# A change to a kernel

A Trainium2 kernel in raw Bass. Each change is traced through the code before it is run; then its result is given, and at the end why.

## The inputs

From the reference program:

~~~python
kernel_name = 'mk_xattn_ffn_d4_seqx_r8_99d41a'
~~~

The reference program's inputs, by name, type and shape:

~~~text
x: float32 [64, 64, 128]
ctx_1024: float32 [64, 64, 128]
mask_BxS2_bk0: bool [64, 64]
L0_xattn_Wq: float32 [128, 8]
L0_xattn_bq: float32 [8]
L0_xattn_Wout: float32 [128, 128]
L0_xattn_bout: float32 [128]
L0_ffn_Wr: float32 [128, 8]
L0_ffn_W1: float32 [8, 128, 512]
L0_ffn_W2: float32 [8, 512, 128]
L1_xattn_ifgate_w: float32 [16, 384]
L1_xattn_ifgate_b: float32 [16]
L1_xattn_outnorm_w: float32 [128]
L1_ffn_router_w: float32 [8, 128]
L1_ffn_router_b: float32 [8]
L1_ffn_lang_w: float32 [4, 128]
L1_ffn_lang_b: float32 [4]
L1_ffn_w1: float32 [8, 128, 512]
L1_ffn_b1: float32 [8, 512]
L1_ffn_w2: float32 [8, 512, 128]
L1_ffn_b2: float32 [8, 128]
L2_xattn_Wq: float32 [128, 128]
L2_xattn_bq: float32 [128]
L2_xattn_Wk: float32 [128, 128]
L2_xattn_bk: float32 [128]
L2_xattn_Wv: float32 [128, 128]
L2_xattn_bv: float32 [128]
L2_xattn_Wo: float32 [128, 128]
L2_xattn_bo: float32 [128]
L2_ffn_gate_w: float32 [16, 128]
L2_ffn_Wg: float32 [16, 512, 128]
L2_ffn_Wu: float32 [16, 512, 128]
L2_ffn_Wd: float32 [16, 128, 512]
L2_ffn_Sg: float32 [256, 128]
L2_ffn_Su: float32 [256, 128]
L2_ffn_Sd: float32 [128, 256]
L3_xattn_q_w: float32 [128, 128]
L3_xattn_q_b: float32 [128]
L3_xattn_kv_w: float32 [128, 256]
L3_xattn_kv_b: float32 [256]
L3_xattn_proj_w: float32 [128, 128]
L3_xattn_proj_b: float32 [128]
L3_ffn_rw1: float32 [128, 512]
L3_ffn_rb1: float32 [512]
L3_ffn_rw2: float32 [512, 8]
L3_ffn_rb2: float32 [8]
L3_ffn_W1: float32 [8, 128, 512]
L3_ffn_b1: float32 [8, 512]
L3_ffn_W2: float32 [8, 512, 128]
L3_ffn_b2: float32 [8, 128]
~~~

## The kernel

This version passes the check below. Parts that the changes do not touch are left out, as marked.

~~~python
from contextlib import ExitStack
import concourse.bass as bass
from concourse import mybir
STAGES = 8
ALU = mybir.AluOpType
ACT = mybir.ActivationFunctionType
F32 = mybir.dt.float32
I32 = mybir.dt.int32
U8 = mybir.dt.uint8
BF16 = mybir.dt.bfloat16
AX = mybir.AxisListType
P = 128
B, S, D = 64, 64, 128
T = B * S
NT = T // P
CH = 512
NC = T // CH
TPC = CH // P
FF = 512
# ... lines 20 to 24 left out
SEG_RING = 16
CODE0 = 63
XROW = 144
GROW = D + 2
class Kernel:
    def __init__(self, nc, ctx, dram):
# ... lines 31 to 37 left out
        self.ident = self.sb("ident", [P, P])
        self.spare = self.sb("spare", [1, 1])
        self.ones = self.sb("ones", [P, P])
        self.psum = ctx.enter_context(nc.psum_tensor("psum", [P, 8 * CH], F32))
        self.bank = [self.psum[:, i * CH:(i + 1) * CH] for i in range(8)]
    def sb(self, name, shape, dt=F32):
        return self.ctx.enter_context(self.nc.sbuf_tensor(name, shape, dt))
    def sem(self, name):
        self.sems.append(self.nc.alloc_semaphore(name=name))
        return self.sems[-1]
# ... lines 48 to 58 left out
        self.eng, self.sem, self.n = eng, sem, 0
# ... lines 60 to 67 left out
def load_inputs(k):
# ... lines 69 to 72 left out
    k.zeros = k.sb("zeros", [P, XROW])
# ... lines 74 to 78 left out
    with nc.Block() as block:
# ... lines 80 to 100 left out
        def _(pool):
            nc.gpsimd.memset(k.zeros[:], 0.0).then_inc(filled, 1)
            nc.gpsimd.memset(k.ones[:], 1.0)
            nc.gpsimd.memset(k.ident[:], 0.0).then_inc(filled, 1)
# ... lines 105 to 115 left out
class Weights:
# ... lines 117 to 120 left out
    def sb(self, name, shape, dt=F32):
        return self.st.enter_context(self.k.nc.sbuf_tensor(f"{self.tag}_{name}", shape, dt))
# ... lines 123 to 207 left out
class ContextOfMasked:
# ... lines 209 to 221 left out
    def tensor_first(self, pe):
        k, w, nc = self.k, self.w, self.k.nc
        pe.wait_ge(w.loaded, w.TOTAL)
        nc.tensor.transpose(k.bank[6][:, 0:P], w.w[:, 2, :], k.ident[:]).then_inc(self.wv_turned, 1)
# ... lines 226 to 253 left out
    def scalar_first(self, act):
# ... lines 255 to 258 left out
        nc.scalar.copy(w.wv_turned[:], k.bank[6][:, 0:P]).then_inc(self.wv_copied, 1)
        for c in range(self.EARLY):
            self.copy_key(act, c)
    def scalar_rest(self, act):
        k, w, nc = self.k, self.w, self.k.nc
        act.wait_ge(self.wvo_done, 1)
        nc.scalar.copy(w.wvo[:], k.bank[6][:, P:2 * P]).then_inc(self.wvo_copied, 1)
# ... lines 266 to 268 left out
        for c in range(NC):
            act.wait_ge(self.v_done, c + 1)
            nc.scalar.copy(flat(w.vo[:, c * TPC:(c + 1) * TPC, :]), k.bank[4 + c % 2][:]).then_inc(self.v_out, 1)
        act.wait_ge(self.row_made, 3)
        nc.scalar.copy(w.row[:], w.row_f[:]).then_inc(self.row_cast, 1)
# ... lines 274 to 282 left out
class ChoiceWeights(Weights):
    TOTAL, NX, W, SS = 64, 16, 32, 2
# ... lines 285 to 298 left out
class HeadsWeights(Weights):
    TOTAL, PARITIES, COLS = 144, 2, 9
    VW = PARITIES * COLS
    VB = 8 * VW
# ... lines 303 to 322 left out
class ContextOfHeads:
# ... lines 324 to 347 left out
    def scalar_clear(self, act, c):
        zeros = self.k.zeros[:, 0:self.w.VB].rearrange("p (o c w) -> p o c w", o=1, w=self.w.VW)
        self.k.nc.scalar.copy(self.w.vb[:, self.sequences(c)], zeros.broadcast_to((P, self.BC, 8, self.w.VW))).then_inc(self.cleared, 1)
# ... lines 351 to 372 left out
class RouterWeights(Weights):
    TOTAL, W = 64, 32
# ... lines 375 to 387 left out
def layer_norm(k, n, w):
# ... lines 389 to 394 left out
    with ExitStack() as st:
# ... lines 396 to 401 left out
        with nc.Block() as block:
            @block.vector
            def _(dve):
# ... lines 405 to 426 left out
                def copy(g):
                    dve.wait_ge(turned, g + 1)
                    nc.vector.tensor_copy(k.xnT[:, g * CH:(g + 1) * CH], k.bank[g][:]).then_inc(copied["dve"], 1)
# ... lines 430 to 460 left out
            def _(act):
# ... lines 462 to 464 left out
                def copy(g):
                    act.wait_ge(turned, g + 1)
                    nc.scalar.copy(k.xnT[:, g * CH:(g + 1) * CH], k.bank[g][:]).then_inc(copied["act"], 1)
# ... lines 468 to 476 left out
def autocorrelation_attention(k, weights):
    nc = k.nc
    DH, TOP, W = 8, 11, 32
# ... lines 480 to 482 left out
    with ExitStack() as st:
        def sb(name, shape, dt=F32):
            return st.enter_context(nc.sbuf_tensor(f"a0_{name}", shape, dt))
        def sem(name):
            return k.sem(f"a0_{name}")
# ... lines 488 to 506 left out
        with nc.Block() as block:
            @block.sync
            def _(sp):
# ... lines 510 to 512 left out
                sp.dma_start(skew[:], bass.AP(d_gram.tensor, 0, [[P + 1, S], [1, S]])).then_inc(sk, 16)
# ... lines 514 to 516 left out
                sp.dma_start(circ[:], bass.AP(d_w.tensor, 0, [[P - 1, S], [1, S]])).then_inc(ci, 16)
# ... lines 518 to 573 left out
            def _(act):
# ... lines 575 to 579 left out
                nc.scalar.copy(v[:].rearrange("m (c f) -> m c f", c=4),
                               k.psum[0:S, 0:4 * CH].rearrange("m (c f) -> m c f", c=4)[:, :, 0:P]).then_inc(vc, 1)
# ... lines 582 to 584 left out
                nc.scalar.copy(wroll[:].rearrange("m e n -> m (e n)"), k.bank[7][0:S, 0:2 * D]).then_inc(wrc, 1)
                act.wait_ge(yd, 1)
                nc.scalar.copy(y[:].rearrange("p t n -> p (t n)"), k.bank[4][:, 0:2 * D]).then_inc(yc, 1)
                k.load_root_table()
            @block.vector
            def _(dve):
# ... lines 591 to 614 left out
                for g in range(NC):
                    dve.wait_ge(om, g + 1)
                    xs = flat(k.x[:, g * TPC:(g + 1) * TPC, :])
                    nc.vector.tensor_tensor(xs, k.bank[g % 4][:], xs, ALU.add).then_inc(xa, 1)
                    dve.wait_ge(xa, g + 1)
                    for t in range(TPC):
                        tile_stats(k, g * TPC + t)
# ... lines 622 to 666 left out
def bc(ap, shape, axis):
    names = list("abcd"[:len(ap.shape)])
    if axis == len(names):
        src = " ".join(names[:-1]) + f" ({names[-1]} o)"
    else:
        src = " ".join(names[:axis]) + f" (o {names[axis]}) " + " ".join(names[axis + 1:])
    out = names[:axis] + ["o"] + names[axis:]
    return ap.rearrange(f"{src} -> {' '.join(out)}", o=1).broadcast_to(shape)
# ... lines 675 to 680 left out
def route(k, st, m, weights, beside=None):
    nc, tag = k.nc, m.tag
    def sb(name, shape, dt=F32):
        return st.enter_context(nc.sbuf_tensor(f"{tag}_{name}", shape, dt))
    SH = (P, NT, NE)
    GR = 8
    N, W = m.parts, 32
# ... lines 688 to 693 left out
    m.src = sb("src", [P, m.cols], I32) if m.choices == 2 else m.dst
    m.expert, m.code = sb("expert", [1, N], I32), sb("code", [1, N], I32)
    m.mine = sb("mine", [P, N])
    with ExitStack() as tmp:
        def tb(name, shape, dt=F32):
            return tmp.enter_context(nc.sbuf_tensor(f"{tag}_{name}", shape, dt))
# ... lines 700 to 706 left out
        begun, below = tb("begun", [P, 4, N]), tb("below", [P, N])
        tile_f, tile_no = tb("tile_f", [1, N]), tb("tile_no", [1, 2, N], I32)
        slot, sloti, sloti2 = tb("slot", [P, 2, NT]), tb("sloti", [P, 2, NT], I32), tb("sloti2", [P, 2, NT], I32)
# ... lines 710 to 727 left out
        with nc.Block() as block:
            @block.sync
            def _(sp):
                for dst, src in weights:
                    sp.dma_start(dst, src).then_inc(wl, 16)
# ... lines 733 to 735 left out
            def _(dve):
                step = Steps(dve, steps)
                TT, TS, RED = nc.vector.tensor_tensor, nc.vector.tensor_scalar, nc.vector.tensor_reduce
                def pick(src, best, onehot):
                    step(RED(best, src, AX.X, ALU.max))
                    step(TT(t1[:], src, bc(best, SH, 2), ALU.is_equal))
# ... lines 742 to 787 left out
                for c, hot in enumerate((oh1, oh2)[:m.choices]):
                    step(TT(t1[:], hot[:], slotv[:].rearrange("p e j -> p j e"), ALU.mult))
                    step(RED(slot[:, c, :], t1[:], AX.X, ALU.add))
                n = m.choices
                step(nc.vector.tensor_copy(sloti[:, 0:n], slot[:, 0:n]))
# ... lines 793 to 799 left out
                def begin_parts():
                    dve.wait_ge(rows_turned, 2)
                    late_step(nc.vector.tensor_copy(part_cols[:].rearrange("p a b -> p (a b)"), k.bank[7][:, 0:2 * P]))
                    TS(begun[:], k.part_no[:, :, 0:N], part_cols[:, 0, 0:1], None, ALU.is_ge).then_inc(parts_begun, 1)
                def finish_parts():
                    dve.wait_ge(parts_found, 1)
                    expert, upto, off_at, from_ = [k.bank[7][:, b * N:(b + 1) * N] for b in (0, 2, 3, 1)]
                    TT(m.mine[:], k.slot_at[:, 0:N], from_, ALU.is_ge).then_inc(late, 1)
                    TT(below[:], k.slot_at[:, 0:N], upto, ALU.is_lt).then_inc(late, 1)
                    TT(tile_f[:], k.iota_f[0:1, 0:N], off_at[0:1], ALU.subtract).then_inc(late, 1)
# ... lines 810 to 836 left out
                if m.choices == 2:
                    late_step(TS(choice_i[:], ti[:], 1, None, ALU.bitwise_and))
                    TS(m.src[:], m.dst[:], 1, None, ALU.arith_shift_right)
# ... lines 840 to 861 left out
            def _(pe):
# ... lines 863 to 871 left out
                for i in range(2):
                    nc.tensor.transpose(k.bank[7][:, i * P:(i + 1) * P], part_rows[:, i, :], k.ident[:]).then_inc(rows_turned, 1)
                for g in range(NG):
# ... lines 875 to 878 left out
                                                start=at == 0, stop=at == NT * m.choices - 1)
                    last.then_inc(one_used, 1)
                    if g == TURN + 1:
                        pe.wait_ge(parts_begun, 1)
                        nc.tensor.matmul(k.bank[7][:, 0:4 * N], part_cols[:, 1, :], flat(begun[:]), start=True, stop=True).then_inc(parts_found, 1)
                    if g == NG - 2 and m.b1 is not None:
                        pe.wait_ge(wl, 16 * len(weights))
                        nc.tensor.transpose(k.bank[0][:, 0:NE * HS], m.b1_rows[:], k.ident[0:NE * HS, 0:NE * HS]).then_inc(b1_turned, 1)
                if beside is not None:
                    beside.tensor_last(pe)
def count_any(m):
    return 13
def experts(k, m, out=None):
    nc, tag = k.nc, m.tag
    M, N = m.packed, m.parts
    RX, RY, RT = 28, SEG_RING, 4
    LATE = NE - 1
    BH, BY = (k.bank[4], k.bank[5]), (k.bank[6], k.bank[7])
    with ExitStack() as st:
        def sb(name, shape, dt=F32):
            return st.enter_context(nc.sbuf_tensor(f"{tag}_{name}", shape, dt))
        xs = sb("xs", [P, RX, GROW])
        slot_gate, part_gate = sb("slot_gate", [P, RY]), sb("part_gate", [P, RT])
        xsT = sb("xsT", [P, RT, P])
        w1e = sb("w1e", [P, RT, FF])
        hpre = sb("hpre", [P, 2, HS, P]) if m.b1 is not None else None
        hT = sb("hT", [P, RT, HS, P])
        y = sb("y", [P, RY, D])
        y_sum = sb("y_sum", [P, RT, D]) if m.b2 is not None else None
        gathered = [k.sem(f"{tag}_gathered{u}") for u in range(RX)]
        scattered = [k.sem(f"{tag}_scattered{u}") for u in range(RY)]
        x_turned, x_copied, w_copied, up, biased, activated, down, y_ready, gate_kept, y_summed, y_cleared, part_gated = [k.sem(f"{tag}_{s}") for s in (
            "x_turned", "x_copied", "w_copied", "up_done", "biased", "activated", "down_done", "y_ready", "gate_kept", "y_summed",
            "y_cleared", "part_gated")]
        up_read = activated if m.b1 is None else biased
        PARTS, TP = 4, NT // 4
        back = [k.sem(f"{tag}_y_back{q}") for q in range(PARTS)]
        second, whole, pool_added, stored = [k.sem(f"{tag}_{s}") for s in ("second_added", "first_added", "first_added_by_pool", "out_stored")]
        QUARTER = TP * m.choices * D
        results = [(m.w1, m.w2)[q // 2][:, q % 2 * QUARTER:(q % 2 + 1) * QUARTER].rearrange("p (j c d) -> p j c d", j=TP, c=m.choices)
                   for q in range(PARTS)]
        def tiles(q):
            return slice(q * TP, (q + 1) * TP)
        def code_of(eng, n):
            code = eng.value_load(m.code[0:1, n:n + 1], min_val=0, max_val=(NE - 1) * FF + RY - 1)
            return eng.snap(code & ((NE - 1) * FF)), eng.snap(code & (RY - 1))
        def last_part(t):
            return min(t + LATE, N - 1)
        def landed(eng, sems, t):
            eng.wait_ge(sems[t % len(sems)], 16 * (t // len(sems) + 1))
        def add(eng, c, q):
            eng.wait_ge(back[q], 16)
            return eng.tensor_tensor(k.x[:, tiles(q), :], results[q][:, :, c, :], k.x[:, tiles(q), :], ALU.add)
        def wait_whole(eng, q):
            eng.wait_ge((whole, pool_added)[q % 2], q // 2 + 1)
        with nc.Block() as block:
            @block.sync
            def _(sp):
                sp.wait_ge(w_copied, N)
                for u in range(RY):
                    sp.wait_ge(scattered[u], 16 * len(range(u, M, RY)))
                rows = k.d_y[0:m.choices * T, :].rearrange("(p j c) d -> p j c d", j=NT, c=m.choices)
                for q in range(PARTS):
                    sp.dma_start(results[q], rows[:, tiles(q)]).then_inc(back[q], 16)
                if out is not None:
                    for q in range(PARTS):
                        wait_whole(sp, q)
                        sp.dma_start(out[:, tiles(q), :], k.x[:, tiles(q), :]).then_inc(stored, 16)
                    sp.wait_ge(stored, 16 * PARTS)
            @block.gpsimd
            def _(pool):
                def gather(t):
                    nc.gpsimd.indirect_dma_start(xs[:, t % RX, :], None, k.d_xn,
                                                 bass.IndirectOffsetOnAxis(m.src[:, t:t + 1], 0)).then_inc(gathered[t % RX], 16)
                def scatter(t):
                    nc.gpsimd.indirect_dma_start(k.d_y, bass.IndirectOffsetOnAxis(m.dst[:, t:t + 1], 0),
                                                 y[:, t % RY, :], None).then_inc(scattered[t % RY], 16)
                for t in range(RX):
                    gather(t)
                for t in range(M):
                    if t + RX < M:
                        pool.wait_ge(x_turned, t + 1)
                        pool.wait_ge(gate_kept, t + 1)
                        gather(t + RX)
                    pool.wait_ge(y_ready, last_part(t) + 1)
                    scatter(t)
                nc.gpsimd.drain()
                for q in range(1, PARTS, 2):
                    if m.choices == 2:
                        pool.wait_ge(second, q + 1)
                    add(nc.gpsimd, 0, q).then_inc(pool_added, 1)
            @block.tensor
# ... lines 971 to 982 stand in the diff
                    pe.wait_ge(x_copied, n + 1)
                    wait(pe, up_read, n - 1)
                    for s in range(HS):
                        last = nc.tensor.matmul(BH[n % 2][:, s * P:(s + 1) * P], w1e[:, u, s * P:(s + 1) * P],
                                                xsT[:, u, :], start=True, stop=True)
                    last.then_inc(up, 1)
                def down_proj(n, e):
                    pe.wait_ge(activated, n + 1)
                    wait(pe, y_ready, n - 1)
                    for s in range(HS):
                        last = nc.tensor.matmul(BY[n % 2][:, 0:D], hT[:, n % RT, s, :], m.w2[:, bass.ds(e + s * D, D)],
# ... lines 994 to 1014 stand in the diff
                    nc.scalar.copy(w1e[:, n % RT, :], m.w1[:, bass.ds(codes.pop(n), FF)]).then_inc(w_copied, 1)
                def activate(n):
                    wait(act, down, n - RT + 1)
                    if m.b1 is None:
                        act.wait_ge(up, n + 1)
                        src = BH[n % 2][:]
                    else:
# ... lines 1022 to 1038 stand in the diff
            @block.vector
            def _(dve):
                codes = {}
                def bias(n):
                    dve.wait_ge(up, n + 1)
                    wait(dve, activated, n - 1)
                    nc.vector.tensor_tensor(hpre[:, n % 2], BH[n % 2][:].rearrange("p (s t) -> p s t", s=HS),
                                            bc(m.b1[:, bass.ds(codes[n][0] >> 7, HS)], (P, HS, P), 2), ALU.add).then_inc(biased, 1)
                def keep_gate(t):
                    landed(dve, gathered, t)
                    wait(dve, part_gated, last_part(t - RY) + 1 if t >= RY else 0)
                    row, at = xs[:, t % RX], slot_gate[:, t % RY:t % RY + 1]
                    if m.choices == 1:
                        nc.vector.tensor_scalar(at, row[:, D:D + 1], 1.0, None, ALU.mult).then_inc(gate_kept, 1)
                    else:
                        nc.vector.scalar_tensor_tensor(out=at, in0=row[:, D + 1:D + 2], scalar=m.second[:, t:t + 1],
                                                       in1=row[:, D:D + 1], op0=ALU.mult, op1=ALU.add).then_inc(gate_kept, 1)
                def gate_part(n):
                    dve.wait_ge(gate_kept, min(n, M - 1) + 1)
                    wait(dve, y_ready, n - RT + 1)
                    nc.vector.tensor_tensor(part_gate[:, n % RT:n % RT + 1], slot_gate[:, bass.ds(codes[n][1], 1)], m.mine[:, n:n + 1],
                                            ALU.mult).then_inc(part_gated, 1)
                def clear_y(t):
                    if t >= RY:
                        landed(dve, scattered, t - RY)
                    nc.vector.memset(y[:, t % RY, :], 0.0).then_inc(y_cleared, 1)
                def add_part(n):
                    e, slot = codes.pop(n)
                    dve.wait_ge(down, n + 1)
                    src = BY[n % 2][:, 0:D]
                    if m.b2 is not None:
                        wait(dve, y_ready, n - RT + 1)
                        nc.vector.tensor_tensor(y_sum[:, n % RT, :], src, m.b2[:, bass.ds(e >> 2, D)], ALU.add).then_inc(y_summed, 1)
                        dve.wait_ge(y_summed, n + 1)
                        src = y_sum[:, n % RT, :]
                    dve.wait_ge(part_gated, n + 1)
                    dve.wait_ge(y_cleared, min(n, M - 1) + 1)
                    wait(dve, y_ready, n)
                    rows = y[:, bass.ds(slot, 1), :].rearrange("p o d -> p (o d)")
                    nc.vector.scalar_tensor_tensor(out=rows, in0=src, scalar=part_gate[:, n % RT:n % RT + 1], in1=rows,
# ... lines 1079 to 1091 stand in the diff
                    if n + 3 < N:
                        codes[n + 3] = code_of(dve, n + 3)
                    if n + 3 < M:
                        keep_gate(n + 3)
                    if RY <= n < M:
                        clear_y(n)
                    gate_part(n)
                    add_part(n)
                def measure(q):
                    wait_whole(dve, q)
                    for t in range(TP):
                        tile_stats(k, q * TP + t)
                for q in range(PARTS):
                    if m.choices == 2:
                        add(nc.vector, 1, q).then_inc(second, 1)
                        dve.wait_ge(second, q + 1)
                    if q % 2 == 0:
                        add(nc.vector, 0, q).then_inc(whole, 1)
                    elif out is None and q == 1:
                        measure(0)
                if out is None:
                    for q in range(1, PARTS):
                        measure(q)
def token_logits(k, tag, lg, w, cols, loaded, total, bias=None):
    nc = k.nc
    W = 32
    with ExitStack() as st:
        lgT = st.enter_context(nc.sbuf_tensor(f"{tag}_lgT", [P, 2, CH], F32))
        done, copied_a, copied_d, turned = [k.sem(f"{tag}_logits_{s}") for s in ("done", "copied_act", "copied_dve", "turned")]
        with nc.Block() as block:
            @block.tensor
            def _(pe):
# ... lines 1124 to 1129 left out
                for r in range(2):
                    pe.wait_ge((copied_a, copied_d)[r], 1)
                    for b in range(4):
                        last = nc.tensor.transpose(k.bank[2 + r][:, b * P:(b + 1) * P], lgT[:, r, b * P:(b + 1) * P], k.ident[:])
                    last.then_inc(turned, 1)
            @block.scalar
            def _(act):
                act.wait_ge(done, 1)
                nc.scalar.copy(lgT[:, 0, :], k.bank[0][:]).then_inc(copied_a, 1)
# ... lines 1139 to 1151 left out
def moe_top1(k, weights):
    nc = k.nc
    with ExitStack() as st:
        def sb(name, shape, dt=F32):
            return st.enter_context(nc.sbuf_tensor(name, shape, dt))
# ... lines 1157 to 1194 left out
def mlstm(k, weights):
    nc = k.nc
    NH, DH, CAP = 8, 16, 15.0
    G, W = NH // 2, 32
    HW = DH + 1
    VW = 2 * HW
    VB = G * VW
    ROW = T // 4
    HALF = ROW // 2
    with ExitStack() as st:
        def sb(name, shape, dt=F32):
            return st.enter_context(nc.sbuf_tensor(f"a1_{name}", shape, dt))
        def sem(name):
            return k.sem(f"a1_{name}")
# ... lines 1209 to 1253 left out
        S_BANKS = k.psum[:, 0:4 * CH].rearrange("p (g f) -> p g f", g=4)[:, :, 0:6 * S].rearrange("p g (b x) -> p g b x", b=2)[:, :, :, 0:S]
        E_BANKS = k.psum[:, 4 * CH:6 * CH].rearrange("p (b f) -> p b f", b=2)[:, :, 0:G * S]
        def pv_bank(u):
            return k.bank[6 + u]
        def load_maxima(eng, p):
            for u in range(2):
                for b in range(2):
                    at = 4 * u + 2 * b + p
                    src = d_m.rearrange("(g p) (m u b t) -> p u b m g t", p=2, u=2, b=2, t=S)[p, u, b]
                    eng.dma_start(mrow[at:at + 1].rearrange("o m (g t) -> o m g t", g=G), src).then_inc(m_in, 16)
        def spread_values(n, copy):
            h, q = n % 2, n // 2
            bs = slice(q * B // 2, (q + 1) * B // 2)
            copy(vb[h * S:(h + 1) * S, bs, :, h * HW:h * HW + DH],
                 v2[h * S:(h + 1) * S].rearrange("s (b g t d) -> s b g t d", b=B, t=2, d=DH)[:, bs, :, h, :]).then_inc(spread, 1)
        with nc.Block() as block:
# ... lines 1270 to 1284 left out
            def _(pool):
# ... lines 1286 to 1302 left out
                def norm(m, u):
                    pool.wait_ge(evacuated, m + 1)
                    wait(pool, reduced, m - 1)
                    hm = v2[:, bass.ds(m * VB, VB)].rearrange("p (h w) -> p h w", w=HW)[:, :, 0:DH]
                    g.tensor_tensor(sq[u][:], hm, hm, ALU.mult).then_inc(squared, 1)
                    g.tensor_tensor(hg.rearrange("p j h d -> p (j h d)")[:, bass.ds(m * D, D)].rearrange("p (h d) -> p h d", d=DH), hm,
                                    gain[:].rearrange("p (h d) -> p h d", d=DH), ALU.mult).then_inc(gained, 1)
                def body(m, u):
                    wait(pool, s_done, m - 1)
                    g.tensor_tensor(qs[u][:], k.xnT[:, bass.ds(m * P, P)], k.ones[:], ALU.mult)
                    g.tensor_tensor(km[u][:], bc(k.ctxT[:, bass.ds(m * P, P)].rearrange("d (b s) -> d b s", b=2), (P, 2, 2, S), 2),
# ... lines 1314 to 1319 left out
                for c in range(NT // 8):
                    js = slice(8 * c, 8 * c + 8)
                    pool.wait_ge(scaled, c + 1)
                    xs = flat(k.x[:, js, :])
                    g.tensor_tensor(xs, hg[:, js].rearrange("p j h d -> p (j h d)"), xs, ALU.add).then_inc(x_added, 1)
            @block.tensor
            def _(pe):
                pe.wait_ge(w_ready, 1)
                for q in (1, 0):
                    for i, src in enumerate((k.xnT, k.ctxT)):
                        for r in range(2):
                            for c in range(4):
                                at = c * ROW + r * HALF
                                last = nc.tensor.matmul(k.bank[2 * q + r][c * W:(c + 1) * W, :], w[:, q, i, :], src[:, at:at + HALF],
# ... lines 1334 to 1337 left out
                for n in range(16):
                    block_n = pre_i.rearrange("q r f -> q (r f)")[:, n * S:(n + 1) * S]
                    for h in range(2):
                        last = nc.tensor.matmul(k.bank[4 + n // 4][h * S:(h + 1) * S, (n % 4) * P:(n % 4 + 1) * P], block_n, k.ident[:],
                                                start=True, stop=True)
                last.then_inc(a_turned, 1)
                def decay(m, u):
                    if reached(m, 1):
                        pe.wait_ge(e_ready, m)
                    for b in range(2):
                        last = nc.tensor.matmul(k.bank[4 + b][:, 0:G * S], neg[:, 2 * (2 * u + b):2 * (2 * u + b) + 2, :].rearrange("r p s -> r (p s)"),
                                                mrow[:].rearrange("o m f -> o (m f)")[:, bass.ds((m - u) * (G * S // 2), G * S)],
# ... lines 1350 to 1360 left out
                def weigh(m, u):
# ... lines 1362 to 1364 left out
                    both = vbuf[:, bass.ds(2 * m * VB, 3 * VB)]
# ... lines 1366 to 1385 left out
                for n in range(8):
                    last = nc.tensor.transpose(k.bank[6 + n // 4][:, (n % 4) * P:(n % 4 + 1) * P],
                                               pre_f.rearrange("q r f -> q (r f)")[:, n * P:(n + 1) * P], k.ident[:])
# ... lines 1389 to 1393 left out
            def _(act):
# ... lines 1395 to 1409 left out
                nc.scalar.copy(neg[S:, :, :], bc(k.ident[S:, S:], (S, 8, S), 1)).then_inc(negated, 1)
# ... lines 1411 to 1440 left out
            def _(dve):
# ... lines 1442 to 1484 left out
                def square_sum(m, u):
                    dve.wait_ge(squared, m + 1)
                    nc.vector.tensor_reduce(ss[:].rearrange("p j h -> p (j h)")[:, bass.ds(m * NH, NH)], sq[u][:], AX.X, ALU.add).then_inc(reduced, 1)
# ... lines 1488 to 1496 left out
                nc.vector.tensor_copy(em[:].rearrange("p (c n) h -> p n c h", c=4),
                                      k.psum[:, 6 * CH:8 * CH].rearrange("p (n c w) -> p n c w", c=4, w=W)[:, :, :, 0:NH]).then_inc(em_copied, 1)
# ... lines 1499 to 1524 left out
def moe_langs(k, weights):
    nc = k.nc
    NL = 4
    with ExitStack() as st:
        def sb(name, shape, dt=F32):
            return st.enter_context(nc.sbuf_tensor(f"f1_{name}", shape, dt))
# ... lines 1531 to 1534 left out
        both = sb("both", [P, NT, NE + NL])
# ... lines 1536 to 1569 left out
def moe_mlp_router(k, weights):
    nc = k.nc
    with ExitStack() as st:
        def sb(name, shape, dt=F32):
            return st.enter_context(nc.sbuf_tensor(f"f3_{name}", shape, dt))
# ... lines 1575 to 1577 left out
        W, GC = 32, 4
# ... lines 1579 to 1583 left out
        up, act_done, down, copied, turned = [k.sem("f3_router_" + s) for s in (
            "up_done", "relu_done", "second_done", "logits_copied", "logits_turned")]
        with nc.Block() as block:
            @block.tensor
            def _(pe):
                pe.wait_ge(got, weights.TOTAL)
                def ups(c):
                    for s in range(HS):
                        wait(pe, act_done, HS * (c - 1) + s + 1)
                        nc.tensor.matmul(k.bank[s][:], rw1[:, s * P:(s + 1) * P], k.xnT[:, c * CH:(c + 1) * CH],
                                         start=True, stop=True).then_inc(up, 1)
                def downs(r):
# ... lines 1596 to 1600 left out
                    last.then_inc(down, 1)
# ... lines 1602 to 1616 left out
            def _(act):
                act.wait_ge(got, weights.TOTAL)
                for c in range(NC):
                    if c >= len(hidden):
                        act.wait_ge(down, 1)
                    for s in range(HS):
                        act.wait_ge(up, HS * c + s + 1)
                        nc.scalar.activation(hidden[c % len(hidden)][:, s, :], k.bank[s][:], ACT.Relu, bias=rb1[:, s:s + 1]).then_inc(act_done, 1)
            @block.vector
            def _(dve):
                dve.wait_ge(got, weights.TOTAL)
                for r in range(2):
                    dve.wait_ge(down, r + 1)
# ... lines 1630 to 1636 left out
def masked_attention(k, w):
# ... lines 1638 to 1641 left out
    with ExitStack() as st:
        def sb(name, shape, dt=F32):
            return st.enter_context(nc.sbuf_tensor(f"a2_{name}", shape, dt))
        def sem(name):
            return k.sem(f"a2_{name}")
# ... lines 1647 to 1651 left out
        dropped, zeroed, biased, q_done, q_out, s_done, maxed, shifted, expd, summed, inverted, turned, pT_ready, pv, added = [sem(n) for n in (
            "masks_made", "weights_zeroed", "x_biased", "q_done", "q_copied", "scores_done", "maximum_found", "scores_shifted", "exp_done",
            "sums_done", "sums_inverted", "weights_turned", "turned_copied", "pv_done", "x_added")]
        with nc.Block() as block:
            @block.gpsimd
            def _(pool):
                for u in range(2):
                    nc.gpsimd.memset(pd[u][:], 0.0).then_inc(zeroed, 1)
                for g in range(G):
                    gs = slice(g * GP, (g + 1) * GP)
                    nc.gpsimd.tensor_tensor(k.x[:, gs, :], k.x[:, gs, :], bc(w.bias[:], (P, GP, D), 1), ALU.add).then_inc(biased, 1)
# ... lines 1663 to 1710 left out
            def _(act):
# ... lines 1712 to 1728 left out
                for g in range(G):
                    if g + 2 < G:
                        copy_queries(g + 2)
                    for h in range(H):
# ... lines 1733 to 1735 left out
                        nc.scalar.copy(flat(pT[:, h * TPC:(h + 1) * TPC, :]), k.bank[4 + h][:]).then_inc(pT_ready, 1)
# ... lines 1737 to 1740 left out
            def _(dve):
# ... lines 1742 to 1758 left out
                def add(g):
                    dve.wait_ge(biased, g + 1)
# ... lines 1761 to 1778 left out
def multi_head_attention(k, weights):
    nc = k.nc
    NH, DH = 16, 8
    NB, NS = 4, 4
    NC8 = NH // 2
    VW = 2 * (DH + 1)
    VN = S
    VB = NC8 * VW
    SCALE = DH ** -0.5
    with ExitStack() as st:
        def sb(name, shape, dt=F32):
            return st.enter_context(nc.sbuf_tensor(f"a3_{name}", shape, dt))
        def sem(name):
            return k.sem(f"a3_{name}")
# ... lines 1793 to 1797 left out
        slot = sb("slot", [P, NS])
# ... lines 1799 to 1824 left out
        with nc.Block() as block:
            @block.gpsimd
            def _(pool):
# ... lines 1828 to 1836 left out
                def body(m, u):
                    if isinstance(m, int):
                        pool.wait_ge(q_out, m // TPC + 1)
# ... lines 1840 to 1842 left out
                    g.tensor_tensor(km[u][:], bc(kT[:, ts].rearrange("d (b s) -> d b s", b=2), (P, 2, NS, S), 2),
                                    slot[:].rearrange("d (o h w) -> d o h w", o=1, w=1).broadcast_to((P, 2, NS, S)), ALU.mult).then_inc(kq_ready, 1)
                    xs = flat(k.x[:])[:, bass.ds(m * D, D)]
                    g.tensor_tensor(xs, xs, pb[:], ALU.add).then_inc(x_biased, 1)
# ... lines 1847 to 1853 left out
            def _(pe):
# ... lines 1855 to 1886 left out
                def turn_heads(m, u):
                    pe.wait_ge(o_ready, m + 1)
                    wait(pe, added, m)
                    nc.tensor.transpose(OT[:, 0:P], o[u][:].rearrange("r c h d -> r (c h d)"), k.ident[:]).then_inc(o_turned, 1)
# ... lines 1891 to 1917 left out
            def _(act):
# ... lines 1919 to 1925 left out
                def copy_turned(m, u):
                    for q in range(2):
# ... lines 1928 to 1930 left out
                        nc.scalar.copy(flat(pT[u][:, 4 * q:4 * q + 4, :]), k.bank[4 + q][:]).then_inc(pT_ready, 1)
                def copy_heads(m, u):
                    act.wait_ge(o_turned, m + 1)
                    wait(act, out_done, m - 1)
                    nc.scalar.copy(oT[u][:], OT[:, 0:P]).then_inc(oT_ready, 1)
# ... lines 1936 to 1947 left out
            def _(dve):
# ... lines 1949 to 1951 left out
                nc.vector.tensor_reduce(slot[:], k.head16[:].rearrange("d (g h) -> d h g", g=NB), AX.X, ALU.add).then_inc(bias_made, 1)
# ... lines 1953 to 1974 left out
                def add(m):
                    dve.wait_ge(out_done, m + 1)
                    dve.wait_ge(x_biased, m + 1)
                    xs = flat(k.x[:])[:, bass.ds(m * D, D)]
                    TT(xs, OT[:, 2 * P:3 * P], xs, ALU.add).then_inc(added, 1)
# ... lines 1980 to 1998 left out
def expert_choice(k, weights):
    nc = k.nc
    NX, CAP = 16, 2 * T // 16
    CT = CAP // P
    SC = (P, NT, NX)
    DIGITS = 15
    W, SS, LO, HI = 32, 2, 32, 16
    EG = P // LO
# ... lines 2007 to 2010 left out
    with ExitStack() as st:
        def sb(name, shape, dt=F32):
            return st.enter_context(nc.sbuf_tensor(f"f2_{name}", shape, dt))
        def sem(name):
            return k.sem(f"f2_{name}")
# ... lines 2016 to 2041 left out
        slots = sb("slots", [P, HI, EG])
        bits = sb("bits", [P, EG, CT], I32)
        token = sb("token", [P, NX, CT], I32)
        xs = sb("xs", [P, 2, CT, XROW])
        kept = sb("kept", [P, 2, CT])
        xsT = sb("xsT", [P, 2, CAP])
# ... lines 2048 to 2058 left out
        gathered = [[sem(f"gathered{u}{t}") for t in range(CT)] for u in range(2)]
        scattered, loaded = sem("scattered"), [sem(f"w_loaded{u}") for u in range(2)]
        turned, xsT_ready, up, gelu, mul, down, y_ready, scores_kept = [sem(s) for s in (
# ... lines 2062 to 2067 left out
        with nc.Block() as block:
            @block.sync
            def _(sp):
# ... lines 2071 to 2074 left out
                def weights(i):
                    for u in range(2):
                        e = 2 * i + u
                        wait(sp, down, e - 1)
                        for dst, name in ((wg[:, u], "WgT"), (wu[:, u], "WuT")):
                            src = k.dram[name].rearrange("e d f -> (e d) f")[bass.ds(e * D, D)]
                            sp.dma_start(dst, src).then_inc(loaded[u], 16)
                        src = k.dram["WdT"].rearrange("e f d -> (e f) d")[bass.ds(e * FF, FF)]
                        sp.dma_start(wd[:, u], src.rearrange("(s h) d -> h s d", s=HS)).then_inc(loaded[u], 16)
# ... lines 2084 to 2095 left out
            def _(pool):
# ... lines 2097 to 2139 left out
                def gather(e):
                    if e % EG == 0:
                        pool.wait_ge(tokens_ready, e // EG + 1)
                    for t in range(CT):
                        nc.gpsimd.indirect_dma_start(xs[:, e % 2, t, :], None, k.d_xs,
                                                     bass.IndirectOffsetOnAxis(token[:, e, t:t + 1], 0)).then_inc(gathered[e % 2][t], 16)
# ... lines 2146 to 2149 left out
                for e in range(NX):
# ... lines 2151 to 2154 left out
                    pool.wait_ge(y_ready, e + 1)
# ... lines 2156 to 2161 left out
            def _(pe):
# ... lines 2163 to 2207 left out
                nc.tensor.transpose(k.bank[5][:, 0:P], thr_w[:], k.ident[:]).then_inc(thr_turned, 1)
# ... lines 2209 to 2237 left out
                def turn(i, u):
                    e = 2 * i + u
                    wait(pe, xsT_ready, e)
                    for t in range(CT):
                        pe.wait_ge(gathered[u][t], 16 * (i + 1))
                        last = nc.tensor.transpose(k.bank[0][:, t * P:(t + 1) * P], xs[:, u, t, 0:D], k.ident[:])
                    last.then_inc(turned, 1)
                def up_slice(i, u, s):
# ... lines 2246 to 2252 left out
                    last.then_inc(up, 1)
                def body(i, group=0, end=False):
                    for u in range(2):
# ... lines 2256 to 2270 left out
                        wait(pe, y_ready, e)
# ... lines 2272 to 2275 left out
                        last.then_inc(down, 1)
# ... lines 2277 to 2293 left out
            def _(act):
                act.wait_ge(lgT_done, 1)
                nc.scalar.copy(lgT[:, 0, :], k.bank[6][:]).then_inc(lgT_copied0, 1)
# ... lines 2297 to 2300 left out
                def read_up(c, s):
# ... lines 2302 to 2304 left out
                    nc.scalar.copy(us[:, c % 2, s, :], k.bank[2 + s][:]).then_inc(sh_read, 1)
                def read_out(c):
                    act.wait_ge(sh_down, c + 1)
                    wait(act, sh_added, c - 1)
                    nc.scalar.copy(so[:, c % 2, :], k.bank[4][:]).then_inc(sh_out, 1)
# ... lines 2310 to 2315 left out
                def copy(i, u):
                    e = 2 * i + u
                    act.wait_ge(turned, e + 1)
                    wait(act, up, HS * (e - 1))
                    nc.scalar.copy(xsT[:, u, :], k.bank[0][:]).then_inc(xsT_ready, 1)
# ... lines 2321 to 2511 left out
def kernel(**inputs):
# ... lines 2513 to 2517 left out
    for name, a in lay_out(inputs).items():
# ... lines 2519 to 2522 left out
        dram[name] = nc.dram_tensor(f"in_{name}", a.shape, mybir.dt.from_np(a.dtype), kind="ExternalInput").ap()
    dram["out"] = nc.dram_tensor("out", (B, S, D), F32, kind="ExternalOutput").ap()
# ... lines 2525 to 2527 left out
~~~

## The check

Each version is built for the chip and then run in the instruction-level simulator with its race detector on. The run must end, and the outputs must be finite and agree with the reference within bounds. A version can fail by a data race, a semaphore race, a deadlock, NaN or inf, wrong values, a read of memory that it has not written, or a refusal by the build. The simulator fills memory that was never written with NaN and refuses most reads of bytes that still belong to an earlier tile.

## Change 1, to the kernel above

~~~diff
--- before.py
+++ after.py
@@ -971,12 +971,11 @@
             def _(pe):
                 def expert_of(n):
                     return pe.value_load(m.expert[0:1, n:n + 1], min_val=0, max_val=(NE - 1) * FF)
-                def turn_x(g):
-                    if g >= RY // TPC:
-                        pe.wait_ge(x_copied, last_part(g * TPC + TPC - 1 - RY) + 1)
-                    for t in range(g * TPC, (g + 1) * TPC):
-                        landed(pe, gathered, t)
-                        nc.tensor.transpose(k.psum[:, t % RY * P:(t % RY + 1) * P], xs[:, t % RX, 0:D], k.ident[:]).then_inc(x_turned, 1)
+                def turn_x(t):
+                    if t >= RY:
+                        pe.wait_ge(x_copied, last_part(t - RY) + 1)
+                    landed(pe, gathered, t)
+                    nc.tensor.transpose(k.psum[:, t % RY * P:(t % RY + 1) * P], xs[:, t % RX, 0:D], k.ident[:]).then_inc(x_turned, 1)
                 def up_proj(n):
                     u = n % RT
                     pe.wait_ge(w_copied, n + 1)
@@ -994,21 +993,25 @@
                                                 start=s == 0, stop=s == HS - 1)
                     last.then_inc(down, 1)
                 turn_x(0)
+                turn_x(1)
                 up_proj(0)
+                turn_x(2)
                 up_proj(1)
                 for n in range(N):
                     e = expert_of(n)
                     if n + 2 < N:
                         up_proj(n + 2)
-                    if n % TPC == 0 and n + TPC < M:
-                        turn_x(n // TPC + 1)
                     down_proj(n, e)
+                    if n + 3 < M:
+                        turn_x(n + 3)
             @block.scalar
             def _(act):
-                codes = {}
+                codes, slots = {}, {}
+                def read_code(n):
+                    codes[n], slots[n] = code_of(act, n)
                 def copy_x(n):
-                    codes[n], slot = code_of(act, n)
-                    act.wait_ge(x_turned, min(n // TPC * TPC + TPC, M))
+                    slot = slots.pop(n)
+                    act.wait_ge(x_turned, min(n, M - 1) + 1)
                     wait(act, up, n - RT + 1)
                     nc.scalar.copy(xsT[:, n % RT, :], k.psum[:, bass.ds(slot * P, P)]).then_inc(x_copied, 1)
                 def copy_w(n):
@@ -1022,17 +1025,26 @@
                         act.wait_ge(biased, n + 1)
                         src = hpre[:, n % 2].rearrange("p s t -> p (s t)")
                     nc.scalar.activation(hT[:, n % RT].rearrange("p s t -> p (s t)"), src, m.act).then_inc(activated, 1)
-                for n in range(4):
-                    copy_x(n)
+                nc.scalar.activation(k.spare[:], k.zeros[0:1, 0:1], m.act)
+                for n in range(2):
+                    read_code(n)
                     copy_w(n)
-                    if 1 <= n < 3:
-                        activate(n - 1)
+                copy_x(0)
+                copy_x(1)
+                read_code(2)
+                copy_w(2)
+                activate(0)
+                copy_x(2)
+                read_code(3)
+                copy_w(3)
+                activate(1)
                 for n in range(N):
-                    if n + 4 < N:
-                        copy_x(n + 4)
+                    if n + 3 < N:
+                        copy_x(n + 3)
                     if n + 2 < N:
                         activate(n + 2)
                     if n + 4 < N:
+                        read_code(n + 4)
                         copy_w(n + 4)
                 if out is None:
                     k.load_root_table()
@@ -1079,13 +1091,13 @@
                                                    op0=ALU.mult, op1=ALU.add).then_inc(y_ready, 1)
                 for t in range(RY):
                     clear_y(t)
-                for t in range(3):
-                    keep_gate(t)
                 for n in range(3):
                     codes[n] = code_of(dve, n)
                 for n in range(2):
+                    keep_gate(n)
                     if m.b1 is not None:
                         bias(n)
+                keep_gate(2)
                 for n in range(N):
                     if n + 2 < N and m.b1 is not None:
                         bias(n + 2)
~~~

### Trace

**Step 1: the hunks in order.**
- Hunk 1: `turn_x` now takes one tile `t` instead of a group of four. It writes `k.psum[:, t % RY * P:...]`, reads `xs[:, t % RX]`, waits on `x_copied` and `gathered`, and increments `x_turned`.
- Hunk 2, PE: the prologue becomes turn 0, turn 1, up 0, turn 2, up 1. Each loop trip is up(n+2), down(n), turn(n+3).
- Hunk 2, ACT: `read_code` is split out, with a new `slots` dict. `copy_x` waits for `min(n, M - 1) + 1` instead of a whole group.
- Hunk 3: a new activation writes `k.spare` from `k.zeros`. The ACT prologue is reordered, and the loop runs copy_x(n+3), activate(n+2), read_code(n+4), copy_w(n+4).
- Hunk 4: DVE puts `keep_gate(0)`, `keep_gate(1)` and `keep_gate(2)` around the first `bias` calls.

**Step 2: tile and bank arithmetic.** `RY` is `SEG_RING` = 16 and `P` is 128, so the turned tiles take columns 0 to 2047 of `k.psum`. That is four banks of `CH` = 512, four tiles to a bank. Tiles 0 to 3 are in bank 0, tiles 4 to 7 in bank 1, and tile 16 is back in bank 0. `BH` is banks 4 and 5, `BY` banks 6 and 7, so these do not meet the ring.

**Step 3: is a tile overwritten before its last reader?** `turn_x(t)` with t >= 16 has `pe.wait_ge(x_copied, last_part(t - RY) + 1)`. Tile t-16 is read by parts up to `last_part(t - RY)`, and `copy_x` increments in part order. The bytes are covered per tile.

**Step 4: does `copy_x` find its tile written?** By the same `last_part` design, part n uses a tile no later than n. The wait `x_turned >= min(n, M - 1) + 1` covers tile min(n, M-1), and transposes complete in program order. For part 0 the value is 1, for part 1 it is 2, for part 2 it is 3. The bytes are there.

**Step 5: the same bank, PE writing and ACT reading, in the prologue.** PE issues:
- turn_x(0): `x_turned` becomes 1.
- turn_x(1): it waits only for `gathered[1] >= 16`; t < 16, so there is no wait on `x_copied`.
- up_proj(0): it waits for `x_copied >= 1`.
- turn_x(2), then up_proj(1), which waits for `x_copied >= 2`.

ACT issues copy_w(0), copy_w(1), then copy_x(0) with `x_turned >= 1`, then copy_x(1) with `x_turned >= 2`.

Can copy_x(0) read bank 0 while turn_x(1) writes bank 0? copy_x(0) starts as soon as transpose 0 is done. turn_x(1) depends on its own gather and on nothing that ACT does. No semaphore links the two in either direction. Part 0 can only read tile 0, columns 0 to 127, and turn_x(1) writes columns 128 to 255 of that bank on all 128 partitions.

The columns are disjoint, but the Trainium skill's PSUM page says that two engines on the same bank and quadrant at once raise `PSUM_COLLISION`, disjoint columns included, and that guarding goes by bank and quadrant rather than by address. So this pair is an unordered conflict.

**Step 6: the second pair.** After up_proj(0), PE knows `x_copied >= 1` and issues turn_x(2) into columns 256 to 383 of bank 0. copy_x(1) waits for `x_turned >= 2`, which turn_x(1) has met already. Nothing makes turn_x(2) follow copy_x(1), and copy_x(1) does not wait for value 3. This is again bank 0 on two engines, unordered. Two `copy_w` calls before copy_x(0) may delay ACT, but a delay is not an order.

**Step 7: what the removed lines did.** The old `copy_x` waited for `min(n // TPC * TPC + TPC, M)`, so parts 0 to 3 waited for 4, the whole of bank 0. The old `turn_x(g)` waited for the last copy of the group that held the bank before. Together they kept a bank with one engine at a time. The diff removes both.

**Step 8: does the loop repeat the conflict?** Trip n = 0: up_proj(2) waits for `x_copied >= 3`, so copy_x(2) is done before turn_x(3). copy_x(3) waits for `x_turned >= 4`. Trip 1: up_proj(3) waits for `x_copied >= 4`, then turn_x(4). In a middle trip n = 10, up_proj(12) waits for 13, then turn_x(13), and copy_x(13) waits for 14. The loop alternates strictly, so copies and turns do not overlap there. At the last turn, n = M-4, the same holds. The conflict is confined to the prologue.

**Step 9: is `copy_w` still guarded?** The last quoted lines give `copy_w(n)` no wait of its own. copy_w(n+4) overwrites `w1e` slot n % 4, read by up_proj(n), so `up >= n + 1` is needed. copy_x(n+3) only waits for `up` n. activate(n+2) stands between and waits for `up` n+3, or for `biased` n+3, which DVE gives after `up` n+3. That closes it. In the prologue all four slots are fresh.

**Step 10: can it hang?** copy_x(3) needs turn_x(3), after down_proj(0), which needs `activated >= 1`; activate(0) comes earlier on ACT and needs `up` 1, from up_proj(0), which needs copy_x(0). up_proj(2) needs copy_w(2) and copy_x(2), both in the ACT prologue. In trip n, up_proj(n+2) needs copy_w(n+2) and copy_x(n+2), issued earlier. On DVE, bias(0) and bias(1) need `up` 1 and 2, which do not depend on `keep_gate`. No cycle appears.

**Step 11: dictionaries and new operand.** read_code(0) to read_code(3) precede copy_x(0) to copy_x(3), and read_code(n+4) precedes copy_x(n+4) in the next trip; each `pop` finds its key. `k.zeros` is filled by the Pool memset in `load_inputs`. `k.spare` is [1, 1] in SBUF and legal for ACT; its other uses are in lines left out.

**Step 12: weighing.** Data values, counts and progress all hold. What stands is bank 0 in the prologue: turn_x(1) against copy_x(0), and turn_x(2) against copy_x(1), ordered by no semaphore. A detector that tracks PSUM by bank should report this. If it tracks only bytes, or only overlaps that happen in simulated time, the version could pass. The forecast is a data race by PSUM bank conflict.

Verdict before the run: it fails with a data race (chance of passing: 27 in 100).

### Result

The version failed with a data race.

~~~text
PsumBankConflict: PSUM bank conflict (core 0): PE WRITE(psum) and the earlier Activation READ(psum) both use PSUM bank 0, partitions 0-31, and nothing orders them: the earlier instruction is Activation instruction #41 and engine PE is only synchronized with Activation instructions through #37.
Prior Instruction I-3202 : ACT TensorCopy out=[dt.float32@f0_xsT_set:[[512, 128], [1, 128]]] in=[dt.float32@psum_set:R[Activation_tmp_3209][[4096, 128], [1, 128]]]  update:S[f0_x_copied]++1
Current Instruction I-1377 :  PE Matmult wait:S[f0_gathered1]>=16 out=[dt.float32@psum_set+128:[[4096, 128], [1, 128]]] in=[dt.float32@ident_set:[[128, 128], [1, 128]], dt.float32@f0_xs_set+130:[[3640, 128], [1, 128]]] start_tensor_calc=True stop_tensor_calc=True is_transpose=True tile_size=(128, 128) tile_position=(0, 0)  update:S[f0_x_turned]++1
~~~

## Trying a fix

Step 5 found it: PE's `psum_set+128`, `xs_set+130`, `f0_gathered1` are turn_x(1); Activation #41, writing `f0_xsT`, is copy_x(0). PE knows Activation only through #37. Waits before turn_x(1) and step 6's turn_x(2) supply both orders; later turns follow up_proj's wait.

~~~diff
--- before.py
+++ after.py
@@ -994,6 +994,8 @@
                     last.then_inc(down, 1)
                 turn_x(0)
+                pe.wait_ge(x_copied, 1)
                 turn_x(1)
                 up_proj(0)
+                pe.wait_ge(x_copied, 2)
                 turn_x(2)
                 up_proj(1)
~~~

Each prologue turn now follows the previous copy, while each copy already waits for its own turn, so bank 0 changes hands in order. copy_x(0) needs only transpose 0, and copy_x(1) only transpose 1, so neither wait closes a cycle. The loop already alternates through up_proj. The remaining risk is a later fault hidden by this stop, perhaps around the new activation or left-out waits; a pass is likely. Chance of passing: 88 in 100.

The patched version passed the check.

The run confirms that the two waits remove the reported conflict; it was not run on a chip. The patch cures the fault and keeps the finer turns; `turn_x(1)` and `turn_x(2)` can no longer overlap the preceding copies, which is the overlap that the rule forbids. `up_proj(0)` and `up_proj(1)` already wait for the same counts. Neither wait was tested alone, and no other printed turn needs mending.

## Why change 1 failed

The deciding rule is in the Trainium skill's PSUM page: guard by bank and quadrant, not by address. Before the change, each copy waited until its whole bank was filled, and the next group went to another bank. That page measured collisions at disjoint columns, with wrong data for readers, so on a chip an overlap in time would raise the error and could give the copy wrong data (not run).

The trace in hindsight. The forecast of a data race was right. Step 5 decided it, and step 7 named the removed wait that had protected the bank.

Steps 4 and 5 take it that part n reads no tile later than n, which rests on `route` lines left out. The conflict needs only the shared bank.

The result settles the doubt in step 12: the checker reports an unordered pair in one bank, although by step 5 the columns are disjoint. Step 6's second pair, `turn_x(2)` against `copy_x(1)`, was not reported, and no run tested it alone. The patched version orders both pairs, and its pass agrees with step 8, which found the loop already ordered.

To carry over. When a change makes a PSUM handoff finer than a bank, list every access to the bank, and check that any two accesses by different engines that share a 32-partition quadrant of it are ordered, reads against reads included, even at disjoint columns. Trace the prologue apart from the loop, since the loop's waits may order what the prologue leaves open.
